# A change to a kernel

A Trainium2 kernel in raw Bass for eight cores. Each change is traced through the code before it is run; then its result is given, and at the end why.

## The inputs

From the reference program:

~~~python
kernel_name = 'mk_sandwich_d1_jaxref_1024_84814b'
def setup_inputs(seed: int = 0):
    np.random.seed(seed)
    _w = jnp.asarray
    def _L0_attn_setup():
        import jax, jax.numpy as jnp
        import numpy as np
        HIDDEN = 1024
        HEADS = 16
        HEAD_DIM = HIDDEN // HEADS
        SCALE = HEAD_DIM ** (-0.5)
        EPS = 1e-06
        key = jax.random.key(seed)
        k1, k2, k3, k4, k5 = jax.random.split(key, 5)
        B, S = (2, 2048)
        std = HIDDEN ** (-0.5)
        return {'x': jax.random.normal(k1, (B, S, HIDDEN), dtype=jnp.float32), 'Wq': jax.random.normal(k2, (HIDDEN, HIDDEN), dtype=jnp.float32) * std, 'Wk': jax.random.normal(k3, (HIDDEN, HIDDEN), dtype=jnp.float32) * std, 'Wv': jax.random.normal(k4, (HIDDEN, HIDDEN), dtype=jnp.float32) * std, 'Wo': jax.random.normal(k5, (HIDDEN, HIDDEN), dtype=jnp.float32) * std}
    _L0_attn_in = _L0_attn_setup()
    def _L0_ffn_setup():
        import jax, jax.numpy as jnp
        import numpy as np
        D_IN, D_HID = (1024, 4096)
        def _ternary(key, shape):
            return jax.random.randint(key, shape, -1, 2).astype(jnp.float32)
        def _tlin(x, w, s):
            return jnp.einsum('bsi,oi->bso', x, w) * s
        key = jax.random.key(seed)
        ks = jax.random.split(key, 12)
        inv = lambda fan: 1.0 / np.sqrt(fan).astype(np.float32)
        return {'x': jax.random.normal(ks[0], (4, 2048, D_IN), dtype=jnp.float32), 'w1_w': _ternary(ks[1], (D_HID, D_IN)), 'w1_s': jax.random.uniform(ks[2], (D_HID,), dtype=jnp.float32) * inv(D_IN), 'w2_w': _ternary(ks[3], (D_HID, D_IN)), 'w2_s': jax.random.uniform(ks[4], (D_HID,), dtype=jnp.float32) * inv(D_IN), 'h1_w': _ternary(ks[5], (D_HID, D_HID)), 'h1_s': jax.random.uniform(ks[6], (D_HID,), dtype=jnp.float32) * inv(D_HID), 'h2_w': _ternary(ks[7], (D_HID, D_HID)), 'h2_s': jax.random.uniform(ks[8], (D_HID,), dtype=jnp.float32) * inv(D_HID), 'w3_w': _ternary(ks[9], (D_IN, D_HID)), 'w3_s': jax.random.uniform(ks[10], (D_IN,), dtype=jnp.float32) * inv(D_HID)}
    _L0_ffn_in = _L0_ffn_setup()
    _d = {
        "L0_attn_x": _L0_attn_in["x"],
        "L0_attn_Wq": _L0_attn_in["Wq"],
        "L0_attn_Wk": _L0_attn_in["Wk"],
        "L0_attn_Wv": _L0_attn_in["Wv"],
        "L0_attn_Wo": _L0_attn_in["Wo"],
        "L0_ffn_w1_w": _L0_ffn_in["w1_w"],
        "L0_ffn_w1_s": _L0_ffn_in["w1_s"],
        "L0_ffn_w2_w": _L0_ffn_in["w2_w"],
        "L0_ffn_w2_s": _L0_ffn_in["w2_s"],
        "L0_ffn_h1_w": _L0_ffn_in["h1_w"],
        "L0_ffn_h1_s": _L0_ffn_in["h1_s"],
        "L0_ffn_h2_w": _L0_ffn_in["h2_w"],
        "L0_ffn_h2_s": _L0_ffn_in["h2_s"],
        "L0_ffn_w3_w": _L0_ffn_in["w3_w"],
        "L0_ffn_w3_s": _L0_ffn_in["w3_s"],
    }
    _x0 = _d["L0_attn_x"]
    _d["L0_attn_x"] = jax.random.normal(jax.random.fold_in(jax.random.key(seed), 1), (2, 8192, 1024), dtype=_x0.dtype)
    del _x0
    return _d
~~~

## The kernel

This version passes the check below. Parts that the changes do not touch are left out, as marked.

~~~python
import numpy as np
from contextlib import ExitStack
import concourse.bass as bass
import concourse.mybir as mybir
from concourse.bass_utils import run_bass_kernel_spmd
F32 = mybir.dt.float32
BF16 = mybir.dt.bfloat16
AF = mybir.ActivationFunctionType
ALU = mybir.AluOpType
D, NH, DH, NCD, DHID, NCH = 1024, 16, 64, 8, 4096, 32
S_ALL, T_OWN = 8192, 2048
QT = 512
NQT = T_OWN // QT
BLK = 512
NBLK = S_ALL // BLK
NKC = S_ALL // 128
CK = 1024
NCK = S_ALL // CK
EPS_LN = 1e-5
EPS_ATT = 1e-6
ATT_SCALE = DH ** -0.5
INV_SQRT2 = 0.7071067811865476
WO0, W12_0, H1_0, H2_0, W3_0, NWB = 0, 2, 18, 50, 82, 90
ENGS = ("pe", "act", "dve", "sy", "gp")
class Item:
    def __init__(self, cost, fn, blk=None, last=False):
        self.w, self.fn, self.blk, self.last = cost, fn, blk, last
class Builder:
    def __init__(self):
        self.nc = bass.Bass("TRN2", target_bir_lowering=False)
        self.ctx = ExitStack()
        self.streams = {e: [] for e in ENGS}
        self.sems, self.cnt = {}, {}
        self.waited = {e: {} for e in ENGS}
    def sem(self, name):
        self.sems[name] = self.ctx.enter_context(self.nc.semaphore(name))
        self.cnt[name] = 0
        return name
    def emit(self, eng, fn, waits=(), inc=None, n=1):
        need = {}
        for s, v in waits:
# ... lines 42 to 49 left out
        def closure(e, fn=fn, wl=wl, h=h, n=n):
            for hw, v in wl:
                e.wait_ge(hw, v)
            fn(e).then_inc(h, n)
        self.streams[eng].append(closure)
        return (inc, self.cnt[inc])
    def dma(self, eng, dst, src, sem, waits=()):
        return self.emit(eng, lambda e: e.dma_start(dst, src), waits, inc=sem, n=16)
    def act(self, out, in_, func, waits, **more):
        return self.emit("act", lambda e: e.activation(out, in_, func, **more), waits)
    def now(self, *engs):
        return [(s, self.cnt[s]) for s in engs if self.cnt[s] > 0]
    def put_off(self, ticks, fn):
        if ticks:
            self.steps.append((self.ticks + ticks, fn))
        else:
            fn()
    def tick(self):
        self.ticks += 1
        due = [fn for t, fn in self.steps if t <= self.ticks]
        self.steps = [(t, fn) for t, fn in self.steps if t > self.ticks]
        for fn in due:
            fn()
    def place(self, name, cols, dtype, off_kb, parts=128):
        off = int(off_kb * 1024)
        t = self.nc.alloc_sbuf_tensor_at(name, [parts, cols], dtype, offset=self.base + off)
        return t
    def tensors(self):
        nc = self.nc
        def din(n, s):
            return nc.dram_tensor(n, s, F32, kind="ExternalInput").ap()
# ... lines 81 to 88 left out
        self.out = nc.dram_tensor("out", [NQT, NCD, 128, QT], F32, kind="ExternalOutput").ap()
        self.K_sc = nc.dram_tensor("K_sc", [NCD, 128, S_ALL], BF16).ap()
        self.V_sc = nc.dram_tensor("V_sc", [NCD, 128, S_ALL], BF16).ap()
        self.Q_sc = nc.dram_tensor("Q_sc", [NQT, NCD, 128, QT], BF16).ap()
        self.y1_sc = nc.dram_tensor("y1_sc", [NQT, NCD, 128, QT], F32).ap()
        self.slab = self.ctx.enter_context(nc.sbuf_tensor("slab", [128, 207 * 1024], mybir.dt.uint8))
        self.base = nc.sbuf_base - 207 * 1024
        P = self.place
# ... lines 97 to 110 left out
        def sm(name, cols, dtype=F32):
            nonlocal small
            t = P(name, cols, dtype, small)
            small += -(-cols * (4 if dtype == F32 else 2) // 32) * 32 / 1024
            return t
        self.onesb = sm("onesb", 128, BF16)
        self.onesf = sm("onesf", 128)
        self.idt = sm("idt", 128)
# ... lines 119 to 123 left out
        self.s3b = sm("s3b", 8)
        self.epsl = sm("epsl", 8)
        self.mva = sm("mva", 2 * NKC)
        self.bns = [sm(f"bns{i}", 12) for i in range(2)]
        self.dg = [sm(f"dg{i}", 128) for i in range(2)]
        o = 43.0
        assert small <= o, small
        b = o
        self.wf = {}
        self.wbf = {n: P(n + "b", NCD * D, BF16, b + 16 * i) for i, n in enumerate(("wq", "wk", "wv"))}
        self.xTb = [P(f"xTb{i}", NCD * BLK, BF16, b + 48 + 8 * i) for i in range(2)]
        self.xrb = [P(f"xrb{i}", D, F32, b + 64 + 4 * i) for i in range(2)]
        self.kblk = [P(f"kblk{i}", NCD * BLK, BF16, b + 72 + 8 * i) for i in range(2)]
        self.vblk = [P(f"vblk{i}", NCD * BLK, BF16, b + 88 + 8 * i) for i in range(2)]
        self.oacc = P("oacc", NCD * QT, F32, b + 104)
        self.rsacc = P("rsacc", NCD // 2 * 1024, F32, b + 120)
        self.rs64 = P("rs64", NCD // 2 * QT, F32, b + 136)
        self.q0 = P("q0", NCD * QT, BF16, b + 152)
        self.qst = [P("qst0", QT, BF16, b + 160), P("qst1", QT, BF16, b + 163)]
        self.Rb = [P("Rb0", QT, F32, b + 161), P("Rb1", QT, F32, 24)]
        self.stgB = P("stgB", NCD * D, F32, b + 88)
        self.stgA = P("stgA", NCD * D, F32, b + 120)
        self.io = [P(f"io{i}", QT, F32, b + 2 * i) for i in range(4)]
        self.y1b = P("y1b", NCD * QT, BF16, b + 8)
        self.ln2 = P("ln2", NCD * QT, BF16, b + 8)
        self.wring = [P(f"wring{i}", 4096, BF16, b + 16 + 8 * i) for i in range(3)]
        self.tmp = [P(f"tmp{i}", QT, F32, b + 40 + 2 * i) for i in range(4)]
        self.asq = P("asq", NCD * 2 * QT, BF16, b + 48)
        self.y1 = P("y1", NCD * QT, F32, b + 48)
        self.kring = [P(f"kring{i}", CK, BF16, b + 64 + 2 * i) for i in range(4)]
        self.fb1 = P("fb1", NCH * QT, BF16, b + 72)
        self.fb2 = P("fb2", NCH * QT, BF16, b + 104)
        self.f = P("f", NCD * QT, BF16, b + 104)
        self.fsq = P("fsq", NCD * QT, BF16, b + 112)
        self.tmp += [P(f"tmp{i}", QT, F32, b + 136 + 2 * (i - 4)) for i in (4, 5)]
        self.y1sq = [P(f"y1sq{i}", QT, BF16, b + (140 + i if i < 4 else 156 + i)) for i in range(NCD)]
        self.vring = [P(f"vring{i}", CK, BF16, b + 144 + 2 * i) for i in range(4)]
        self.lnm = [P(f"lnm{i}", QT, F32, b + 152 + 2 * i) for i in range(2)]
        self.lnr = [P(f"lnr{i}", QT, F32, b + 156 + 2 * i) for i in range(2)]
        self.rsx = P("rsx", QT, F32, b + 154)
        self.xs = [P(f"xs{i}", QT, F32, b + (64 if i < 4 else 136) + 2 * i) for i in range(NCD)]
        self.qst8 = [P(f"qst8_{i}", QT, BF16, 12 + i) for i in range(8)]
        ps = lambda n, c: self.ctx.enter_context(nc.psum_tensor(n, [128, c], F32))
        self.psS = ps("psS", 2048)
        self.psO = ps("psO", 512)
        self.psF = [ps(f"psF{i}", 512) for i in range(3)]
    def semaphores(self):
        names = ["pe", "act", "dve", "gp", "ld_c", "ld_wf0", "ld_wf1", "ld_wf2", "ld_wf3", "ld_wv0", "ld_wv1", "ld_wv2",
                 "ld_wv3", "ld_wq0", "ld_wq1", "ld_wq2", "ld_wq3",
                 "ld_x0", "ld_x1", "ld_r0", "ld_r1", "ld_w0", "ld_w1", "ld_w2",
                 "ld_k0", "ld_k1", "ld_k2", "ld_k3", "ld_v0", "ld_v1", "ld_v2", "ld_v3", "ld_q0", "ld_q1",
                 "ld_i0", "ld_i1", "ld_i2", "ld_i3", "st_k0", "st_k1", "st_v0", "st_v1", "st_q0", "st_q1", "st_q2", "st_q3", "st_q4", "st_q5", "st_q6", "st_q7", "st_y",
                 "st_o0", "st_o1", "st_o2", "st_o3"]
        for s in names:
            self.sem(s)
    def bank(self):
        i = self.fq.pop(0)
        return i, self.f_free[i]
    def give(self, i, waits):
        self.f_free[i] = list(waits)
        self.fq.append(i)
    def tslot(self):
        i = self.tn % 6
        self.tn += 1
        return i, self.t_free[i]
    def start(self):
        E = self.emit
        self.fq, self.f_free = [0, 1, 2], [[], [], []]
        E("gp", lambda e: e.memset(self.onesb[:], 1.0))
        E("gp", lambda e: e.memset(self.onesf[:], 1.0))
        self.ones_ok = [E("gp", lambda e: e.memset(self.epsl[:], EPS_LN))]
        self.xfree = [[], []]
        self.load_x(0)
        toks = {}
        quarter = [slice(i * 2 * D, (i + 1) * 2 * D) for i in range(4)]
        toks["wk"] = [self.dma("sy", self.stgA[:, sl], self.wqkv["wk"][:, sl], f"ld_wf{i}")
                      for i, sl in enumerate(quarter)]
        self.rfree = [[], []]
        self.xr_tok = {}
        for t in range(2):
            self.load_r(t)
        toks["wv"] = [self.dma("sy", self.stgB[:, sl], self.wqkv["wv"][:, sl], f"ld_wv{i}")
                      for i, sl in enumerate(quarter)]
        for src, dst in ((self.s1, self.s1b), (self.s2, self.s2b), (self.hs1, self.hs1b),
                         (self.hs2, self.hs2b), (self.ident, self.idt)):
            self.dma("sy", dst[:], src, "ld_c")
        self.c_ok = [self.dma("sy", self.s3b[:], self.s3, "ld_c")]
        self.w_ok["wk"] = self.fold(self.stgA, self.wbf["wk"], toks["wk"], 0)
        for t in range(2):
            self.stats_tile(t)
        toks["wq"] = [self.dma("sy", self.stgA[:, sl], self.wqkv["wq"][:, sl], f"ld_wq{i}", self.w_ok["wk"])
                      for i, sl in enumerate(quarter)]
        self.load_x(1, toks["wv"][-1:])
        items = self.proj_items(0)
        for it in items[:6]:
            it.fn()
        for t in range(2, 4):
            self.stats_tile(t)
# ... lines 222 to 237 left out
        self.stats_rows(4, 8)
        for src, e_, h_ in ((self.hs1b, self.he1, self.hh1), (self.hs2b, self.he2, self.hh2)):
            E("dve", lambda e, s=src, d=e_: e.tensor_scalar_mul(d[:], s[:], INV_SQRT2), self.c_ok)
            E("dve", lambda e, s=src, d=h_: e.tensor_scalar_mul(d[:], s[:], 0.5), self.c_ok)
    def fold(self, stg, dst, toks, slot):
        o = slot * 1024
        for ic in range(NCD):
            sl = slice(ic * D, (ic + 1) * D)
            cv = self.act(dst[:, sl], stg[:, sl], AF.Copy, [toks[ic // 2]])
            for h in range(2):
                last = self.emit("pe", lambda e, ic=ic, h=h: e.matmul(
                    self.psS[:, o + h * 512:o + h * 512 + 512], self.onesb[:],
                    dst[:, ic * D + h * 512: ic * D + h * 512 + 512],
                    start=(ic == 0), stop=(ic == NCD - 1)), [cv] + self.ones_ok + self.s_free[slot])
        toks = []
        for g in range(4):
            sums = bass.AP(self.psS, o + g * 256, [[2048, 128], [0, NCD], [1, 256]])
            cols = lambda t, g=g: bass.AP(t, g * 256, [[NCD * D, 128], [D, NCD], [1, 256]])
            toks.append(self.emit("dve", lambda e, sums=sums, cols=cols: e.scalar_tensor_tensor(
                cols(dst), sums, -1.0 / D, cols(stg), ALU.mult, ALU.add), [last]))
        self.s_free[slot] = [toks[-1]]
        return toks
    def load_x(self, b, waits=()):
        p = b % 2
        src = self.xT[b if b < NBLK else b - NBLK + 2]
        self.xtok[b] = self.dma("gp", self.xTb[p][:], src, f"ld_x{p}", self.xfree[p] + list(waits))
    def load_r(self, t):
        p = t % 2
        self.xr_tok[t] = self.dma("sy", self.xrb[p][:], self.xr[t], f"ld_r{p}", self.rfree[p])
    def stats_tile(self, t):
        p = t % 2
        E = self.emit
        for h in range(2):
            E("dve", lambda e, h=h: e.bn_stats(self.bns[p][:, h * 6:h * 6 + 6],
                                               self.xrb[p][:, h * 512:h * 512 + 512]), [self.xr_tok[t]])
        self.rfree[p] = self.now("dve")
        if t + 2 < NKC:
            self.load_r(t + 2)
        self.var_ok = E("dve", lambda e: e.bn_aggr(self.mva[:, 2 * t:2 * t + 2], self.bns[p][:, 0:12]),
                        self.now("dve"))
    def stats_rows(self, t0, t1):
        var = bass.AP(self.mva, 2 * t0 + 1, [[2 * NKC, 128], [2, t1 - t0]])
        a = self.act(self.rv[:, t0:t1], var, AF.Ln, [self.var_ok] + self.ones_ok, bias=self.epsl[:, 0:1])
        a = self.act(self.rv[:, t0:t1], self.rv[:, t0:t1], AF.Exp, [a], scale=-0.5)
        d = self.emit("dve", lambda e: e.tensor_scalar_mul(self.rk[:, t0:t1], self.rv[:, t0:t1], ATT_SCALE), [a])
        for t in range(t0, t1):
            self.r_ok[t] = [a, d]
    def proj_items(self, pos):
        E = self.emit
# ... lines 287 to 290 left out
        def k_item(oc):
            bk, fw = self.bank()
            def mm(e):
                for ic in range(NCD):
                    i = e.matmul(self.psF[bk][:], self.wbf["wk"][:, ic * D + oc * 128: ic * D + oc * 128 + 128],
                                 x[:, ic * BLK:(ic + 1) * BLK], start=(ic == 0), stop=(ic == NCD - 1))
                return i
            t = E("pe", mm, [self.xtok[pos], self.w_ok["wk"][oc // 2]] + fw)
            kb = self.kblk[p][:, oc * BLK:(oc + 1) * BLK]
            if pos == 0:
                d = self.act(kb, self.psF[bk][:], AF.Copy, [t])
            else:
                d = E("dve", lambda e: e.tensor_copy(kb, self.psF[bk][:]), [t] + self.kfree[p])
            self.give(bk, [d])
            if oc == NCD - 1:
                self.k_ok[b] = [d]
                dst = bass.AP(self.K_sc.tensor, b * BLK, [[S_ALL, 128], [128 * S_ALL, NCD], [1, BLK]])
                src = bass.AP(self.kblk[p], 0, [[NCD * BLK, 128], [BLK, NCD], [1, BLK]])
                self.k_st[b] = self.dma("sy", dst, src, f"st_k{p}", [d])
        def v_item(tk, oh):
            bk, fw = self.bank()
            tg = b * 4 + tk
            def mm(e):
                for ic in range(NCD):
                    i = e.matmul(self.psF[bk][:], x[:, ic * BLK + tk * 128: ic * BLK + tk * 128 + 128],
                                 self.wbf["wv"][:, ic * D + oh * 512: ic * D + oh * 512 + 512],
                                 start=(ic == 0), stop=(ic == NCD - 1))
                return i
            t = E("pe", mm, [self.xtok[pos], self.w_ok["wv"][2 * oh + 1]] + fw)
            dst = bass.AP(self.vblk[p], (oh * 4) * BLK + tk * 128, [[NCD * BLK, 128], [BLK, 4], [1, 128]])
            src = bass.AP(self.psF[bk], 0, [[512, 128], [128, 4], [1, 128]])
            a = self.act(dst, src, AF.Copy, [t] + self.vfree[p] + self.r_ok[tg], scale=self.rv[:, tg:tg + 1])
            self.give(bk, [a])
            if (tk, oh) == (3, 1):
                self.v_ok[b] = [a]
                dst = bass.AP(self.V_sc.tensor, b * BLK, [[S_ALL, 128], [128 * S_ALL, NCD], [1, BLK]])
                src = bass.AP(self.vblk[p], 0, [[NCD * BLK, 128], [BLK, NCD], [1, BLK]])
                self.v_st[b] = self.dma("sy", dst, src, f"st_v{p}", [a])
                if b >= 2:
                    self.x_done(pos)
        Rb = self.Rb[pos % 2]
        rst = {}
        def r_diag(j):
            tg = b * 4 + j
            i = j % 2
            rst[j] = E("dve", lambda e: e.tensor_scalar_mul(self.dg[i][:], self.idt[:], self.rv[:, tg:tg + 1]),
                       self.c_ok + self.r_ok[tg] + self.dg_free[i])
        def r_mm(j, fw):
            i, bk = j % 2, rst["bk"]
            t = E("pe", lambda e: e.matmul(self.psF[bk][:, j * 128:(j + 1) * 128], self.onesf[:], self.dg[i][:],
                                           start=True, stop=True), [rst[j]] + self.ones_ok + fw)
            self.dg_free[i] = [t]
            return t
        def r_a():
            r_diag(0)
            r_diag(1)
        def r_b():
            rst["bk"], fw = self.bank()
            r_mm(0, fw)
            r_mm(1, fw)
            r_diag(2)
            r_diag(3)
        def r_c():
            r_mm(2, [])
            t = r_mm(3, [])
            a = self.act(Rb[:], self.psF[rst["bk"]][:], AF.Copy, [t] + self.rb_free[pos % 2])
            self.give(rst["bk"], [a])
            self.rb_ok[pos % 2] = [a]
        def q_item(oc):
            bk, fw = self.bank()
            def mm(e):
                for ic in range(NCD):
                    i = e.matmul(self.psF[bk][:], self.wbf["wq"][:, ic * D + oc * 128: ic * D + oc * 128 + 128],
                                 x[:, ic * BLK:(ic + 1) * BLK], start=(ic == 0), stop=(ic == NCD - 1))
                return i
            t = E("pe", mm, [self.xtok[pos], self.w_ok["wq"][oc // 2]] + fw)
            if b == 0:
                d = E("dve", lambda e: e.tensor_mul(self.q0[:, oc * QT:(oc + 1) * QT], self.psF[bk][:], Rb[:]),
                      [t] + self.rb_ok[pos % 2])
                self.q0_ok = [d]
            else:
                i = oc % 2 if pos < NBLK else oc
                dst = (self.qst if pos < NBLK else self.qst8)[i]
                d = E("dve", lambda e: e.tensor_mul(dst[:], self.psF[bk][:], Rb[:]),
                      [t] + self.rb_ok[pos % 2] + self.qst_free[i])
                self.qst_free[i] = [self.dma("sy", self.Q_sc[b, oc], dst[:], f"st_q{i}", [d])]
            self.give(bk, [d])
            self.rb_free[pos % 2] = [d]
# ... lines 379 to 381 left out
        if pos < NBLK:
            for oc in range(NCD):
                items.append(Item(8, lambda oc=oc: k_item(oc)))
            for tk in range(4):
                for oh in range(2):
# ... lines 387 to 392 left out
    def x_done(self, b):
        self.xfree[b % 2] = self.now("pe")
        if b + 2 < NBLK + 2:
            self.load_x(b + 2)
    def att_batch(self, kt, koff, k_w, vt, voff, v_w, q_ap, q_w, kcg, first, last, add, done, evac=None,
                  rs=None):
        E = self.emit
# ... lines 400 to 404 left out
            def mm(e, j=j):
                for h in range(2):
                    i = e.matmul(self.psS[:, j * 1024 + h * 512: j * 1024 + h * 512 + 512],
                                 kt[h * 64:h * 64 + 64, koff + j * 128: koff + j * 128 + 128],
                                 q_ap[h * 64:h * 64 + 64], start=True, stop=True)
                return i
# ... lines 411 to 448 left out
    def att_close(self):
        prev, self.pend = self.pend, None
        if prev is not None:
            prev()
    def adds(self, dst, fresh):
        def add(wt, sig):
            E = self.emit
            if fresh:
                return E("dve", lambda e: e.tensor_tensor(dst, wt[:, 0:1024], wt[:, 1024:2048], ALU.add),
                         [sig[1]] + self.acc_w)
            d = E("dve", lambda e: e.tensor_tensor(dst, dst, wt[:, 0:1024], ALU.add), [sig[0]] + self.now("dve"))
            return E("dve", lambda e: e.tensor_tensor(dst, dst, wt[:, 1024:2048], ALU.add), [sig[1], d])
        return add
    def normalise(self, hp, sums, s_w, o_src, o_w, more=None):
        E = self.emit
        st = {}
        def high():
            st["a"] = self.act(self.rhi[:], sums, AF.Copy, s_w + self.rh_free)
        def low():
            st["d"] = E("dve", lambda e: e.tensor_tensor(self.rlo[:], sums, self.rhi[:], ALU.subtract),
                        [st["a"]] + self.rh_free)
            self.acc_w = [st["a"], st["d"]]
        def total():
            bk, fw = self.bank()
            def mm(e):
                for h in range(2):
                    for s, r in enumerate((self.rhi, self.rlo)):
                        i = e.matmul(self.psF[bk][h * 64:h * 64 + 64, :], self.onesb[:, 0:64],
                                     r[:, h * 512:h * 512 + 512], start=(s == 0), stop=(s == 1))
                return i
# ... lines 479 to 488 left out
        def divide():
            r = E("dve", lambda e: e.reciprocal(self.rec[:], self.rec[:]), [st["r"]])
            r = E("dve", lambda e: e.tensor_mul(self.obuf[:, hp * QT:(hp + 1) * QT], o_src, self.rec[:]),
                  [r] + o_w + self.ob_free)
            self.rec_free = [r]
            self.otmp_free = [r]
            self.ob_ok = [r]
            self.n_norm += 1
        for k, fn in enumerate((high, low, total, divide)):
            self.put_off(k + 1, fn)
    def att0_block(self, b):
        E = self.emit
        p = b % 2
        end = b == NBLK - 1
# ... lines 503 to 507 left out
            def plus(s, ps, t):
                if b == 0:
                    return E("dve", lambda e: e.tensor_copy(s, ps[:]), [t] + self.acc_w)
                return E("dve", lambda e: e.tensor_tensor(s, s, ps[:], ALU.add), [t])
            def evac(t, hp=hp, dst=dst, on_pe=on_pe, o=o, plus=plus):
                if end:
                    finish(t, hp, dst, on_pe, o, plus)
                    return
                self.o_free = [plus(o, self.psO, t)]
                if on_pe:
                    self.give(self.rs_bank, [plus(dst, self.psF[self.rs_bank], t)])
                if hp == NCD - 1:
                    self.vfree[p] = [t, self.v_st[b]]
            def done(t, d, hp=hp):
                if d is not None:
                    self.rs_tok[hp] = [d]
# ... lines 524 to 526 left out
                    def mm(e):
                        for h in range(2):
                            for s, r in enumerate((self.rhi, self.rlo)):
                                i = e.matmul(self.psF[bk][h * 64:h * 64 + 64, :], self.onesb[:, 0:64],
                                             r[:, h * 512:h * 512 + 512], start=False, stop=(s == 1))
                        return i
# ... lines 533 to 562 left out
    def chunk_order(self):
        for q in range(1, NQT):
            for hp in range(NCD):
                for ck in range(NCK):
                    yield q, hp, ck
# ... lines 568 to 574 left out
        ring, src, free = ((self.kring, self.K_sc, self.kr_free) if kind == "k" else
                           (self.vring, self.V_sc, self.vr_free))
        st = self.k_st if kind == "k" else self.v_st
        b1 = (ck + 1) * CK // BLK - 1
        w = free[s] + [st[b1], st[b1 - 1]]
        self.kv_tok[kind, n] = self.dma("sy", ring[s][:], src[hp, :, ck * CK:(ck + 1) * CK], f"ld_{kind}{s}", w)
    def load_q(self, n):
        if n >= (NQT - 1) * NCD:
            return
        q, hp = 1 + n // NCD, n % NCD
        self.q_tok[n] = self.dma("sy", self.qring[n % 2][:], self.Q_sc[q, hp], f"ld_q{n % 2}",
                                 self.qr_free[n % 2] + sum(self.qst_free, []))
    def att_rest(self, n_pe):
        n = 0
        for c, (q, hp, ck) in enumerate(self.chunks):
# ... lines 590 to 592 left out
            for g in range(4):
                kc = ck * 8 + g * 2
                first, last = kc == 0, kc == NKC - 2
                on_pe, n = n < n_pe, n + 1
                def done(t, d, c=c, s=s, g=g, last=last, hp=hp, acc=acc, qn=qn, close=(n == n_pe)):
                    if close:
                        a = self.act(self.rsx[:], self.psF[self.rs_bank][:], AF.Copy, [t])
# ... lines 600 to 622 left out
    def load_w(self):
        if not self.w_order or not self.w_slots:
            return
        blk = self.w_order.pop(0)
        s = self.w_slots.pop(0)
        t = self.dma("gp", self.wring[s][:], self.wb[blk[1]], f"ld_w{s}", self.wr_free[s])
        self.w_at[blk] = (s, t)
    def w_use(self, blk):
        s, t = self.w_at[blk]
        return self.wring[s], [t]
    def w_done(self, blk):
        s, _ = self.w_at.pop(blk)
        self.wr_free[s] = self.now("pe")
        self.w_slots.append(s)
        self.load_w()
    def ln_items(self, a_of, sq_of, ready, k, lag, load):
        E = self.emit
        def sums():
            b0, w0 = self.bank()
            b1, w1 = self.bank()
            def mm(src, bk):
                def fn(e):
                    for c in range(NCD):
                        i = e.matmul(self.psF[bk][:], self.onesb[:], src(c), start=(c == 0), stop=(c == NCD - 1))
                    return i
                return fn
            t0 = E("pe", mm(a_of, b0), ready() + w0)
            t1 = E("pe", mm(sq_of, b1), ready() + w1)
            self.ln_pe = [t1]
            m, r = self.lnm[k], self.lnr[k]
            self.ln_ok[k] = None
            st = {}
            def small():
                d = E("dve", lambda e: e.tensor_scalar_mul(m[:], self.psF[b0][:], 1.0 / D), [t0] + self.mr_free[k])
                self.give(b0, [d])
                d = E("dve", lambda e: e.tensor_mul(r[:], m[:], m[:]), [d])
                d = E("dve", lambda e: e.scalar_tensor_tensor(r[:], self.psF[b1][:], 1.0 / D, r[:],
                                                              ALU.mult, ALU.subtract), [t1, d])
                self.give(b1, [d])
                st["d"] = d
            def rstd():
                a = self.act(r[:], r[:], AF.Ln, [st["d"]], bias=self.epsl[:, 0:1])
                a = self.act(r[:], r[:], AF.Exp, [a], scale=-0.5)
                self.ln_ok[k] = [a, st["d"]]
            self.put_off(lag[0], small)
            self.put_off(lag[1], rstd)
            load()
        def all_steps():
            while self.ln_ok[k] is None:
                self.tick()
        self.ln_ready[k] = all_steps
        return [Item(16, sums)]
    def chain_items(self, q):
        E = self.emit
        items = []
        A = lambda c: self.asq[:, c * 1024: c * 1024 + 512]
        SQ = lambda c: self.asq[:, c * 1024 + 512: c * 1024 + 1024]
        xt_of = {}
        end = q == NQT - 1
        lag = (1, 2) if q else (0, 0)
        xs = (lambda c: self.xs[c]) if end else (lambda c: self.io[c % 4])
        def load_all():
            for c in range(NCD):
                xt_of[c] = self.dma("sy", self.xs[c][:], self.xT[q, :, c * QT:(c + 1) * QT],
                                    f"ld_{'kv'[c // 4]}{c % 4}", self.kr_free[c % 4] + self.vr_free[c % 4])
        def load(c):
            if c < NCD and not end:
                i = c % 4
                xt_of[c] = self.dma("sy", self.io[i][:], self.xT[q, :, c * QT:(c + 1) * QT], f"ld_i{i}",
                                    self.io_free[i])
        def wo_item(oc):
            assert self.n_norm == NCD * (q + 1), (q, self.n_norm)
            blk = (q, WO0 + oc // 4)
            wt, ww = self.w_use(blk)
            bk, fw = self.bank()
            def mm(e):
                for ic in range(NCD):
                    i = e.matmul(self.psF[bk][:], wt[:, (oc % 4) * 1024 + ic * 128:(oc % 4) * 1024 + ic * 128 + 128],
                                 self.obuf[:, ic * QT:(ic + 1) * QT], start=(ic == 0), stop=(ic == NCD - 1))
                return i
            t = E("pe", mm, ww + self.ob_ok + fw)
            if oc == 0 and end:
                load_all()
            if oc % 4 == 3:
                self.w_done(blk)
            def out():
                a = self.act(A(oc), self.psF[bk][:], AF.Copy, [t] + self.asq_free)
                a = self.act(SQ(oc), self.psF[bk][:], AF.Square, [t])
                self.give(bk, [a])
                self.a_ok = [a]
# ... lines 713 to 715 left out
        for oc in range(NCD):
            items.append(Item(8, lambda oc=oc: wo_item(oc), (q, WO0 + oc // 4), oc % 4 == 3))
        items += self.ln_items(A, SQ, lambda: self.a_ok, 0, lag, lambda: [load(c) for c in range(4)])
        def y_item(c):
# ... lines 720 to 722 left out
            xt = xt_of[c]
            ts, tw = self.tslot()
            tt = self.tmp[ts]
            y = self.y1[:, c * QT:(c + 1) * QT]
            d = E("dve", lambda e: e.tensor_sub(tt[:], A(c), self.lnm[0][:]), self.ln_ok[0] + tw)
            d = E("dve", lambda e: e.tensor_mul(tt[:], tt[:], self.lnr[0][:]), [d])
            d = E("dve", lambda e: e.tensor_add(y, tt[:], xs(c)[:]), [d, xt] + self.ln_pe)
            self.t_free[ts] = [d]
            self.io_free[i] = [d]
            self.mr_free[0] = [d]
            load(c + 4)
            self.y_st = d if end else self.dma("sy", self.y1_sc[q, c], y, "st_y", [d])
            def copies():
                a = self.act(self.y1b[:, c * QT:(c + 1) * QT], y, AF.Copy, [d] + self.w12_pe)
                a = self.act(self.y1sq[c][:], y, AF.Square, [d])
                self.y_ok[c] = [a]
            if c == 0:
                self.y_ok = {}
            self.put_off(lag[1], copies)
        for c in range(NCD):
            items.append(Item(0, lambda c=c: y_item(c)))
        def all_y():
            while len(self.y_ok) < NCD:
                self.tick()
            return self.y_ok[NCD - 1]
        items += self.ln_items(lambda c: self.y1b[:, c * QT:(c + 1) * QT],
                               lambda c: self.y1sq[c][:], all_y, 0, lag, lambda: None)
        def l_item(c):
            if c == 0:
                self.ln_ready[0]()
            ts, tw = self.tslot()
            tt = self.tmp[ts]
            d = E("dve", lambda e: e.tensor_sub(tt[:], self.y1[:, c * QT:(c + 1) * QT], self.lnm[0][:]),
                  self.ln_ok[0] + tw)
            d = E("dve", lambda e: e.tensor_mul(self.ln2[:, c * QT:(c + 1) * QT], tt[:], self.lnr[0][:]),
                  [d] + self.ln_pe)
            self.t_free[ts] = [d]
            self.mr_free[0] = [d]
            self.l_ok = [d]
            self.asq_free = [d, self.y_st]
            self.y_all[q] = [self.y_st]
        for c in range(NCD):
            items.append(Item(0, lambda c=c: l_item(c)))
        return items
    def w12_items(self, q):
        E = self.emit
        def item(oc):
            blk = (q, W12_0 + oc // 2)
            wt, ww = self.w_use(blk)
            off = (oc % 2) * 2048
            bks = [self.bank(), self.bank()]
            toks = []
            for k in range(2):
                def mm(e, k=k):
                    for ic in range(NCD):
                        i = e.matmul(self.psF[bks[k][0]][:],
                                     wt[:, off + k * 1024 + ic * 128: off + k * 1024 + ic * 128 + 128],
                                     self.ln2[:, ic * QT:(ic + 1) * QT], start=(ic == 0), stop=(ic == NCD - 1))
                    return i
                toks.append(E("pe", mm, ww + self.l_ok + bks[k][1]))
            if oc % 2 == 1:
                self.w_done(blk)
            s, sw = self.tslot()
            u, uw = self.tslot()
            ba, bb = bks[0][0], bks[1][0]
            a = self.act(self.tmp[s][:], self.psF[ba][:], AF.Sigmoid, [toks[0]] + sw, scale=self.s1b[:, oc:oc + 1])
            d = E("dve", lambda e: e.scalar_tensor_tensor(self.tmp[u][:], self.psF[ba][:], self.s1b[:, oc:oc + 1],
                                                          self.tmp[s][:], ALU.mult, ALU.mult), [a] + uw)
            self.t_free[s] = [d]
            self.give(ba, [d])
            d = E("dve", lambda e: e.scalar_tensor_tensor(
                self.fb1[:, oc * QT:(oc + 1) * QT], self.psF[bb][:], self.s2b[:, oc:oc + 1], self.tmp[u][:],
                ALU.mult, ALU.mult), [toks[1], d] + self.fb1_free)
            self.t_free[u] = [d]
            self.give(bb, [d])
            self.fb1_tok[oc] = [d]
            self.w12_pe = [toks[1]]
        return [Item(6, lambda oc=oc: item(oc), (q, W12_0 + oc // 2), oc % 2 == 1) for oc in range(NCH)]
    def h_items(self, q, which):
        E = self.emit
        base, src, dst, he, hh = ((H1_0, self.fb1, self.fb2, self.he1, self.hh1) if which == 1 else
                                  (H2_0, self.fb2, self.fb1, self.he2, self.hh2))
        items = []
        st = {}
        def item(oc, part):
            blk = (q, base + oc)
            wt, ww = self.w_use(blk)
            if part == 0:
                st["bk"], st["fw"] = self.bank()
            bk = st["bk"]
            rdy = (self.fb1_tok if which == 1 else self.fb2_tok)[part * 8 + 7]
            def mm(e):
                for ic in range(part * 8, part * 8 + 8):
                    i = e.matmul(self.psF[bk][:], wt[:, ic * 128:(ic + 1) * 128], src[:, ic * QT:(ic + 1) * QT],
                                 start=(ic == 0), stop=(ic == NCH - 1))
                return i
            t = E("pe", mm, ww + rdy + (st["fw"] if part == 0 else []))
            if part < 3:
                return
            self.w_done(blk)
            hold = {}
            def erf():
                s, sw = self.tslot()
                a = self.act(self.tmp[s][:], self.psF[bk][:], AF.Erf, [t] + sw, scale=he[:, oc:oc + 1])
                hold["s"], hold["a"] = s, a
            def product():
                s, (u, uw) = hold["s"], self.tslot()
                d = E("dve", lambda e: e.scalar_tensor_tensor(self.tmp[u][:], self.tmp[s][:], 1.0, self.psF[bk][:],
                                                              ALU.add, ALU.mult), [hold["a"]] + uw)
                self.t_free[s] = [d]
                self.give(bk, [d])
                hold["u"], hold["d"] = u, d
            def scaled():
                u = hold["u"]
                w = self.fin_w if which == 1 else []
                a = self.act(dst[:, oc * QT:(oc + 1) * QT], self.tmp[u][:], AF.Copy, [hold["d"]] + w,
                             scale=hh[:, oc:oc + 1])
                self.t_free[u] = [a]
                (self.fb2_tok if which == 1 else self.fb1_tok)[oc] = [a]
            for k, fn in enumerate((erf, product, scaled)):
                self.put_off(k + 1, fn)
        for oc in range(NCH):
            for part in range(4):
                items.append(Item(8, lambda oc=oc, part=part: item(oc, part), (q, base + oc), part == 3))
        return items
    def w3_items(self, q):
        E = self.emit
        items = []
        st = {}
        def item(oc, part):
            blk = (q, W3_0 + oc)
            wt, ww = self.w_use(blk)
            if part == 0:
                st["bk"], st["fw"] = self.bank()
            bk = st["bk"]
            rdy = self.fb1_tok[part * 8 + 7]
            def mm(e):
                for ic in range(part * 8, part * 8 + 8):
                    i = e.matmul(self.psF[bk][:], wt[:, ic * 128:(ic + 1) * 128], self.fb1[:, ic * QT:(ic + 1) * QT],
                                 start=(ic == 0), stop=(ic == NCH - 1))
                return i
            t = E("pe", mm, ww + rdy + (st["fw"] if part == 0 else []))
            if part < 3:
                return
            self.w_done(blk)
            self.fb1_free = [t]
            self.f_ok = None
            def out():
                a = self.act(self.f[:, oc * QT:(oc + 1) * QT], self.psF[bk][:], AF.Copy, [t],
                             scale=self.s3b[:, oc:oc + 1])
                a = self.act(self.fsq[:, oc * QT:(oc + 1) * QT], self.psF[bk][:], AF.Square, [t],
                             scale=self.s3b[:, oc:oc + 1])
                self.give(bk, [a])
                self.f_ok = [a]
            self.put_off(1, out)
        for oc in range(NCD):
            for part in range(4):
                items.append(Item(8, lambda oc=oc, part=part: item(oc, part), (q, W3_0 + oc), part == 3))
        return items
    def final_items(self, q):
        E = self.emit
        F = lambda c: self.f[:, c * QT:(c + 1) * QT]
        yt_of = {}
        end = q == NQT - 1
        def load(c):
            if c < NCD and not end:
                yt_of[c] = self.dma("sy", self.io[c % 4][:], self.y1_sc[q, c], f"ld_i{c % 4}",
                                    self.io_free[c % 4] + self.y_all[q])
        items = self.ln_items(F, lambda c: self.fsq[:, c * QT:(c + 1) * QT], lambda: self.f_ok, 1, (0, 1),
                              lambda: [load(c) for c in range(4)])
        def item(c):
            i = c % 4
            if c == 0:
                self.ln_ready[1]()
            if c >= 2:
                load(c + 2)
            ts, tw = self.tslot()
            tt = self.tmp[ts]
            d = E("dve", lambda e: e.tensor_sub(tt[:], F(c), self.lnm[1][:]), self.ln_ok[1] + tw)
            d = E("dve", lambda e: e.tensor_mul(tt[:], tt[:], self.lnr[1][:]), [d])
            y = self.y1[:, c * QT:(c + 1) * QT] if end else self.io[i][:]
            d = E("dve", lambda e: e.tensor_add(y, tt[:], y), [d] + ([] if end else [yt_of[c]]))
            self.t_free[ts] = [d]
            self.mr_free[1] = [d]
            self.io_free[i] = [self.dma("sy", self.out[q, c], y, f"st_o{i}", [d])]
            self.fin_w = [d] + self.ln_pe
        for c in range(NCD):
            items.append(Item(0, lambda c=c: item(c)))
        return items
    def merge(self, items, att, n):
        alike = not any(i.w for i in items)
        total = len(items) if alike else sum(i.w for i in items)
        done = made = 0
        for it in items:
            it.fn()
            done += 1 if alike else it.w
            while made < n * done // total:
                next(att)
                made += 1
            self.tick()
    def build(self):
        self.tensors()
        self.semaphores()
        self.xtok, self.k_ok, self.v_ok, self.k_st, self.v_st = {}, {}, {}, {}, {}
        self.r_ok = {}
        self.pend, self.steps, self.ticks = None, [], 0
        self.ln_ready = [None, None]
        self.wn = self.tn = self.idn = self.n_norm = 0
        self.s_free, self.w_free, self.o_free = [[], []], [[], [], []], []
        self.t_free = [[] for _ in range(6)]
        self.rh_free = self.rec_free = self.otmp_free = self.ob_free = []
        self.acc_w = []
        self.kfree, self.vfree = [[], []], [[], []]
        self.rb_ok, self.rb_free = [[], []], [[], []]
        self.qst_free = [[] for _ in range(8)]
        self.rs_tok = {}
        self.dg_free = [[], []]
        self.w_ok = {}
        self.start()
        self.acc_w = self.w_ok["wv"] + self.w_ok["wq"]
        spans = {b: (2, 4 * b + 8, 4 * b + 16) for b in range(2, 14, 2)}
        spans[1] = (1, 8, 16)
        todo = []
        for b in range(1, NBLK):
            items = self.proj_items(b)
            if b in spans:
                n, t0, t1 = spans[b]
                todo = [list(range(t0, t1))[i::n] for i in range(n)]
                todo = [list(x) for x in np.array_split(np.arange(t0, t1), n)]
                rows = (t0, t1)
            if todo:
                part = todo.pop(0)
                st = [Item(0, lambda t=int(t): self.stats_tile(t)) for t in part]
                if not todo:
                    st.append(Item(0, lambda r=rows: self.stats_rows(*r)))
                out = []
                for i, it in enumerate(items):
                    out.append(it)
                    lo, hi = i * len(st) // len(items), (i + 1) * len(st) // len(items)
                    out += st[lo:hi]
                items = out
            if b == NBLK - 1:
                kept = [self.proj_items(NBLK), self.proj_items(NBLK + 1)]
                for i, its in enumerate(kept):
                    for j in range(3):
                        items.insert(3 + 6 * i + 2 * j, its[j])
            self.merge(items, self.att0_block(b - 1), 16)
            if b == 14:
                self.chunks = list(self.chunk_order())
                self.kvn, self.kv_tok, self.q_tok = {"k": 0, "v": 0}, {}, {}
                self.kr_free = [self.rfree[0] + self.rfree[1] for _ in range(4)]
                self.vr_free = [list(self.w_ok["wq"]) for _ in range(4)]
                self.qr_free = [[], []]
                for _ in range(4):
                    self.load_kv("k")
                    self.load_kv("v")
                self.load_q(0)
                self.load_q(1)
        pd = self.now("pe")
        self.wr_free = [list(pd) for _ in range(3)]
        self.w_slots, self.w_at = [0, 1, 2], {}
        chain = [self.chain_items(q) for q in range(NQT)]
        last = [self.final_items(q) for q in range(NQT)]
        spans = []
        cur = []
        for q in range(NQT):
            cur += self.mix(self.w12_items(q), last[q - 1] if q else [], 2) + self.h_items(q, 1)
            h2, w3 = self.h_items(q, 2), self.w3_items(q)
            if q == NQT - 1:
                cur += h2 + w3 + last[q]
                break
            wo, ln_a, ys, ln_b, ls = self.parts(chain[q + 1])
            cur += h2[:92]
            spans.append(cur)
            for it in h2[100:] + w3[:24]:
                it.w = 3
            cur = h2[92:100] + wo[:4] + h2[100:104] + wo[4:] + h2[104:112] + ln_a
            cur += self.mix(h2[112:], ys, 2) + w3[:3] + ln_b + self.mix(w3[3:22], ls, 2) + w3[22:]
        spans.append(cur)
        order = []
        for it in chain[0] + sum(spans, []):
            if it.blk is not None and it.blk not in order:
                order.append(it.blk)
        self.w_order = order
        for _ in range(3):
            self.load_w()
        self.merge(kept[0][3:] + kept[1][3:], self.att0_block(NBLK - 1), 16)
        n_pe = 22
        att = self.att_rest(n_pe)
        for _ in range(2):
            next(att)
        p0 = self.now("pe", "act", "dve") + [self.k_st[NBLK - 1], self.k_st[NBLK - 2],
                                             self.v_st[NBLK - 1], self.v_st[NBLK - 2]] + sum(self.qst_free, [])
        self.asq_free = list(p0)
        self.t_free = [list(p0) for _ in range(6)]
        self.io_free = [list(p0) for _ in range(4)]
        self.mr_free = [list(p0), list(p0)]
        self.fb1_free, self.fin_w, self.w12_pe = list(p0), list(p0), list(p0)
        self.ln_ok = [[], []]
        self.y_all, self.fb1_tok, self.fb2_tok = {}, {}, {}
        self.acc_w = list(p0)
        wo, ln_a, ys, ln_b, ls = self.parts(chain[0])
        for part, n in ((wo, 4), (ln_a, 3), (ys, 5), (ln_b, 3), (ls, 5)):
            self.merge(part, att, n)
        per = NKC // 2 * NCD
        for i, part in enumerate(spans):
            self.merge(part, att, per - n_pe if i == 0 else per if i < 3 else 0)
            if i < 3:
                self.put_off(1, self.att_close)
        assert not self.steps
        self.fin = [(s, self.cnt[s]) for s in self.cnt if self.cnt[s] > 0]
    def parts(self, chain):
        return chain[:8], chain[8:9], chain[9:17], chain[17:18], chain[18:]
    def mix(self, main, side, lead):
        out = list(main[:lead])
        n, k = len(main) - lead, 0
        for i, it in enumerate(main[lead:]):
            out.append(it)
            while k < len(side) * (i + 1) // n:
                out.append(side[k])
                k += 1
        return out
    def realize(self):
        fin = [(self.sems[s], v) for s, v in self.fin]
        with self.nc.Block() as blk:
            @blk.tensor
            def _(t):
                for fn in self.streams["pe"]:
                    fn(t)
            @blk.scalar
            def _(s):
                for fn in self.streams["act"]:
                    fn(s)
            @blk.vector
            def _(v):
                for fn in self.streams["dve"]:
                    fn(v)
            @blk.sync
            def _(sy):
                for fn in self.streams["sy"]:
                    fn(sy)
                for h, v in fin:
                    sy.wait_ge(h, v)
            @blk.gpsimd
            def _(g):
                for fn in self.streams["gp"]:
                    fn(g)
        self.ctx.close()
        return self.nc
def build():
    b = Builder()
    b.build()
    return b.realize()
def lay_weights(inputs):
    f32 = lambda n: np.asarray(inputs[n], np.float32)
    def proj(W):
        return np.ascontiguousarray(W.T.reshape(NCD, 128, D).transpose(1, 0, 2).reshape(128, NCD * D))
    def blocks(W, nic, noc):
        return W.T.reshape(nic, 128, noc, 128).transpose(2, 1, 0, 3).reshape(noc, 128, nic * 128)
    wo = blocks(f32("L0_attn_Wo"), NCD, NCD)
    w1 = blocks(f32("L0_ffn_w1_w"), NCD, NCH)
    w2 = blocks(f32("L0_ffn_w2_w"), NCD, NCH)
    wb = np.empty((NWB, 128, 4096), np.float32)
    for g in range(2):
        wb[WO0 + g] = wo[4 * g:4 * g + 4].transpose(1, 0, 2).reshape(128, 4096)
    for g in range(16):
        wb[W12_0 + g] = np.stack([w1[2 * g], w2[2 * g], w1[2 * g + 1], w2[2 * g + 1]], 1).reshape(128, 4096)
    wb[H1_0:H1_0 + 32] = blocks(f32("L0_ffn_h1_w"), NCH, NCH)
    wb[H2_0:H2_0 + 32] = blocks(f32("L0_ffn_h2_w"), NCH, NCH)
# ... lines 1092 to 1112 left out
def kernel(**inputs):
    nc = build()
    maps = lay_inputs(inputs)
    res = run_bass_kernel_spmd(nc, maps, core_ids=list(range(8)))
    out = np.empty((2, S_ALL, D), np.float32)
    for c in range(8):
        b, q = c // 4, c % 4
        o = np.asarray(res.results[c]["out"], np.float32)
        out[b, q * T_OWN:(q + 1) * T_OWN] = o.transpose(0, 3, 1, 2).reshape(T_OWN, D)
    return out
~~~

## The check

Each version is built for the chip and then run in the instruction-level simulator with its race detector on. The run must end, and the outputs must be finite and agree with the reference within bounds. A version can fail by a data race, a semaphore race, a deadlock, NaN or inf, wrong values, a read of memory that it has not written, or a refusal by the build. The simulator fills memory that was never written with NaN and refuses most reads of bytes that still belong to an earlier tile.

## Change 1, to the kernel above

~~~diff
--- before.py
+++ after.py
@@ -173,7 +173,7 @@
                  "ld_x0", "ld_x1", "ld_r0", "ld_r1", "ld_w0", "ld_w1", "ld_w2",
                  "ld_k0", "ld_k1", "ld_k2", "ld_k3", "ld_v0", "ld_v1", "ld_v2", "ld_v3", "ld_q0", "ld_q1",
                  "ld_i0", "ld_i1", "ld_i2", "ld_i3", "st_k0", "st_k1", "st_v0", "st_v1", "st_q0", "st_q1", "st_q2", "st_q3", "st_q4", "st_q5", "st_q6", "st_q7", "st_y",
-                 "st_o0", "st_o1", "st_o2", "st_o3"]
+                 "st_o0", "st_o1", "st_o2", "st_o3", "st_e0", "st_e1", "st_e2", "st_e3", "st_e4", "st_e5"]
         for s in names:
             self.sem(s)
     def bank(self):
@@ -867,13 +867,15 @@
             self.w_done(blk)
             self.fb1_free = [t]
             self.f_ok = None
+            if oc == 0:
+                self.f_tok = {}
             def out():
                 a = self.act(self.f[:, oc * QT:(oc + 1) * QT], self.psF[bk][:], AF.Copy, [t],
                              scale=self.s3b[:, oc:oc + 1])
                 a = self.act(self.fsq[:, oc * QT:(oc + 1) * QT], self.psF[bk][:], AF.Square, [t],
                              scale=self.s3b[:, oc:oc + 1])
                 self.give(bk, [a])
-                self.f_ok = [a]
+                self.f_ok = self.f_tok[oc] = [a]
             self.put_off(1, out)
         for oc in range(NCD):
             for part in range(4):
@@ -909,6 +911,43 @@
         for c in range(NCD):
             items.append(Item(0, lambda c=c: item(c)))
         return items
+    def end_items(self, q):
+        E = self.emit
+        F = lambda c: self.f[:, c * QT:(c + 1) * QT]
+        Y = lambda c: self.y1[:, c * QT:(c + 1) * QT]
+        st = {}
+        def sums(c):
+            if c == 0:
+                st["b0"], w0 = self.bank()
+                st["b1"], w1 = self.bank()
+            else:
+                w0 = w1 = []
+            while c not in self.f_tok:
+                self.tick()
+            for b, src, w in ((st["b0"], self.f, w0), (st["b1"], self.fsq, w1)):
+                t = E("pe", lambda e, b=b, src=src: e.matmul(
+                    self.psF[b][:], self.onesb[:], src[:, c * QT:(c + 1) * QT], start=(c == 0), stop=(c == NCD - 1)),
+                    self.f_tok[c] + w)
+            st["t"] = t
+        def rest():
+            sums(NCD - 1)
+            m, r, mr = self.lnm[1], self.lnr[1], self.lnm[0]
+            b0, b1, t = self.psF[st["b0"]], self.psF[st["b1"]], st["t"]
+            self.act(self.bns[0][:, 0:1], self.epsl[:, 0:1], AF.Ln, self.now("dve"))
+            a = self.act(r[:], b0[:], AF.Square, [t] + self.mr_free[1], scale=1.0 / D)
+            d0 = E("dve", lambda e: e.tensor_scalar_mul(m[:], b0[:], 1.0 / D), [t] + self.mr_free[1])
+            d = E("dve", lambda e: e.scalar_tensor_tensor(r[:], b1[:], 1.0 / D, r[:], ALU.mult, ALU.subtract), [t, a])
+            a = self.act(r[:], r[:], AF.Ln, [d], bias=self.epsl[:, 0:1])
+            a = self.act(r[:], r[:], AF.Exp, [a], scale=-0.5)
+            d = E("dve", lambda e: e.tensor_mul(mr[:], m[:], r[:]), [a, d0] + self.mr_free[0])
+            for c in range(NCD):
+                g = E("gp", lambda e, c=c: e.tensor_tensor(Y(c), Y(c), mr[:], ALU.subtract), [d] + self.y_all[q])
+                ts, tw = self.tslot()
+                tt = self.tmp[ts]
+                v = E("dve", lambda e, c=c, tt=tt: e.tensor_mul(tt[:], F(c), r[:]), [a] + tw)
+                o = E("dve", lambda e, c=c, tt=tt: e.tensor_add(tt[:], tt[:], Y(c)), [v, g])
+                self.t_free[ts] = [self.dma("sy", self.out[q, c], tt[:], f"st_e{ts}", [o])]
+        return [Item(0, lambda c=c: sums(c)) for c in range(NCD - 1)] + [Item(0, rest)]
     def merge(self, items, att, n):
         alike = not any(i.w for i in items)
         total = len(items) if alike else sum(i.w for i in items)
@@ -989,7 +1028,11 @@
             cur += self.mix(self.w12_items(q), last[q - 1] if q else [], 2) + self.h_items(q, 1)
             h2, w3 = self.h_items(q, 2), self.w3_items(q)
             if q == NQT - 1:
-                cur += h2 + w3 + last[q]
+                end = self.end_items(q)
+                cur += h2 + w3[:7]
+                for c in range(NCD - 1):
+                    cur += [end[c]] + w3[7 + 4 * c:11 + 4 * c]
+                cur += [end[-1]]
                 break
             wo, ln_a, ys, ln_b, ls = self.parts(chain[q + 1])
             cur += h2[:92]
~~~

### Trace

1. The hunks in order.
 - `semaphores`: six names `st_e0`..`st_e5` are added.
 - `w3_items`: a dict `self.f_tok` is reset at oc 0 (part 3), and `out` records `self.f_tok[oc]`.
 - New `end_items`: two psF banks accumulate sums of `f` and `fsq`. It touches `lnm[0]`, `lnm[1]`, `lnr[1]`, `bns[0]`, `y1`, `tmp`, `self.out[3]` and `st_e*`, and uses PE, ACT, DVE, gp and sy.
 - `build`: for q = 3, `last[3]` is replaced by end items woven into `w3`.

2. Semaphores. The list grows from 55 names to 61, against the 256 on the core, of which some are reserved. `self.fin` is built from all counts, so the final sync wait covers `st_e*`. This closes.

3. Indices of the weave. `w3` has 32 items, and oc k part 3 is item 4k+3. The order is `w3[:7]`, then `end[0]`, `w3[7:11]`, `end[1]`, `w3[11:15]` and so on. For c = 6 the slice `w3[31:35]` holds only item 31, then `end[-1]` follows. All 32 are emitted, in order, so the weight order in `w_order` is unchanged; end items have `blk` None.

4. Is `f_tok[c]` present when `sums(c)` runs? Item 3 does `put_off(1, out)` and `merge` ticks after each item, so `f_tok[0]` exists after item 3, before `end[0]`. `end[3]` follows item 18 and needs item 15. `end[6]` follows item 30 and needs item 27. `rest` calls `sums(7)` after item 31 and its tick. The reset at oc 0 part 3 precedes every recording for q = 3. The `while` loop never spins without end.

5. Do three banks suffice? The last h2 item queues `product` two ticks later, and that gives its bank back during `w3[0:2]`. At `end[0]`, oc 0 has returned its bank and oc 1 (items 4 to 6) holds one, so `fq` has two entries and both are popped. Item 7 finishes oc 1, and its tick runs `self.give(bk, [a])`. Item 8 then finds that one bank. Each later oc repeats this: part 3, tick, give, part 0. `sums` waits on `w0`/`w1` for c = 0 only, which is enough because nobody else is given those banks.

6. Accumulation. `start=(c == 0)`, `stop=(c == NCD - 1)` runs in b0 and b1, while w3 matmuls go to the third bank. On this chip a first-matmul flag clears bits only in its own bank and quadrants, so the open groups survive. The reads of `f` and `fsq` wait on `f_tok[c]`, whose token is the second activation; the first is earlier on ACT, which is strict FIFO. This closes.

7. Overwrite of `fb2` by `f`. `f` and `fsq` lie at b+104..b+120, inside `fb2`. Each `out` waits for a w3 matmul that follows all h2 matmuls on PE; the Trainium skill states that matmuls complete in program order. No hazard there.

8. The dummy `Ln` writes `bns[0][:, 0:1]` after `self.now("dve")`, which covers every `bn_stats` and `bn_aggr`. `epsl` came from gp and was already waited for on ACT in `stats_rows`. Its value is ln(1e-5), finite.

9. The statistics. Square with `scale=1.0 / D` gives mean squared in `r`. DVE then makes b1/D minus `r`, waiting on `[t, a]`. Ln with `epsl`, then Exp with -0.5, each wait on the one before. `mr` = m·r waits on `[a, d0]` and on `mr_free[0]`. The output is f·r + (y1 − m·r), the same value as before. `mr_free[1]` is the last add of `final_items(2)`, after all its readers of `lnm[1]` and `lnr[1]`.

10. Who reads b0, and when? ACT: `a = self.act(r[:], b0[:], AF.Square, [t] + self.mr_free[1], scale=1.0 / D)`. DVE: `d0 = E("dve", lambda e: e.tensor_scalar_mul(m[:], b0[:], 1.0 / D), [t] + self.mr_free[1])`. The waits are identical: neither names the other's token. Both instructions cover 128 partitions and 512 fp32 of one bank, and both become ready at `t`. ACT first passes the dummy `Ln`, which waits only for earlier DVE work, so that does not order Square against `d0` either.

11. Does a pair of reads count? The Trainium skill's PSUM page says two engines on one bank and quadrant at once raise a collision, ScalarE read with VectorE read included, with wrong data for the readers. It asks for a guard by bank × quadrant. In the printed passing code the paired readers are ordered: `w12_items` has Sigmoid on `ba`, then the DVE product waiting on `[a]`; `h_items` has Erf, then the product waiting on `hold["a"]`. The new pair therefore breaks that discipline. If the detector counts only pairs with a write, it passes over this one.

12. b1: only the DVE `scalar_tensor_tensor` reads it, after `t`. One PSUM tensor input there, the other in SBUF. Legal.

13. The gp subtraction on `y1`. All operands are SBUF fp32, legal on that engine. `y_all[3]` is the DVE token of the last y add. ACT copies that read `y1` precede the final Exp on ACT, and `d` waits on it; the `l_item` reads precede `d` on DVE. Each gp instruction touches its own columns.

14. The output loop. Eight `tslot` calls run over six slots; the seventh and eighth wait on `t_free[ts]`, the DMA of that slot. Each `st_e` has at most one transfer in flight, so no two completions mix. `v` waits on `a` and `tw`, `o` on `v` and `g`, the DMA on `o`. `tmp[4]` and `tmp[5]` at b+136..b+140 do not meet `f`, `lnr` or `y1`.

15. `assert not self.steps`: the last `out` is run by the tick after item 31, and `rest` queues nothing. `emit` is partly left out.

16. Weighing. Banks, indices, arithmetic, output slots and `y1` all close. The one open place is step 10: Square on ACT and `d0` on DVE read bank b0 with nothing between them, at nearly the same moment. No writer is involved, so a detector that needs a write would let the version pass; one that follows the bank rule reports a PSUM conflict. The forecast leans slightly to that report.

Verdict before the run: it fails with a data race (chance of passing: 46 in 100).

### Result

The version failed with a data race.

~~~text
PsumBankConflict: PSUM bank conflict (core 0): DVE READ(psF0) and the earlier Activation READ(psF0) both use PSUM bank 5, partitions 0-31, and nothing orders them: the earlier instruction is Activation instruction #3139 and engine DVE is only synchronized with Activation instructions through #3137.
Prior Instruction I-33675 : ACT Activation out=[dt.float32@lnr1_136_set:[[512, 128], [1, 512]]] in=[dt.float32@psF0_set:[[512, 128], [1, 512]], 0, 0.0009765625, 0] func=ActivationFunctionType.Square  update:S[act]++1
Current Instruction I-41523 : DVE TensorScalarPtr out=[dt.float32@lnm1_134_set:[[512, 128], [1, 512]]] in=[dt.float32@psF0_set:[[512, 128], [1, 512]], 0.0009765625] op0=AluOpType.mult reverse0=False op1=AluOpType.bypass reverse1=False apply_transpose=False is_tensor_scalar_addr=False is_scalar_tensor_tensor=False is_tensor_tensor_scan=False negate_second_output=False  update:S[dve]++1
~~~

## Trying a fix

Step 10 found it: Activation #3139 is the Square reading psF0 (bank 5), and the DVE read is `d0`. DVE's knowledge ends at #3137, likely the last `fsq` activation behind `t`, with the dummy `Ln` as #3138. `d0` must wait on the Square's `a`.

~~~diff
--- before.py
+++ after.py
@@ -936,5 +936,5 @@
             self.act(self.bns[0][:, 0:1], self.epsl[:, 0:1], AF.Ln, self.now("dve"))
             a = self.act(r[:], b0[:], AF.Square, [t] + self.mr_free[1], scale=1.0 / D)
-            d0 = E("dve", lambda e: e.tensor_scalar_mul(m[:], b0[:], 1.0 / D), [t] + self.mr_free[1])
+            d0 = E("dve", lambda e: e.tensor_scalar_mul(m[:], b0[:], 1.0 / D), [t, a] + self.mr_free[1])
             d = E("dve", lambda e: e.scalar_tensor_tensor(r[:], b1[:], 1.0 / D, r[:], ALU.mult, ALU.subtract), [t, a])
             a = self.act(r[:], r[:], AF.Ln, [d], bias=self.epsl[:, 0:1])
~~~

At `d0`, `a` is still the Square's token, so the two reads of `psF0` are ordered. Square does not depend on `d0`, so no cycle arises. Bank b1 has only its DVE reader. No count or space changes. The remaining risk is a later fault in the Pool subtraction or the output slots, hidden by this stop; the trace's steps 13 and 14 close on recount. Chance of passing: 91 in 100.

The patched version passed the check.

The run confirms that ordering `d0` behind the Square ends the report and that no later fault was hidden in the Pool subtraction or the output slots; the patched version was not run on a chip. The patch cures the fault. It gives up only the overlap of the two reads of b0; DVE's next instruction already waited for the Square. The printed code shows no other pair to mend.

## Why change 1 failed

Two plain reads of one PSUM bank and quadrant by two engines need an order between them; a shared wait on the matmul that wrote the bank gives none. The message and the Trainium skill's PSUM page agree on this. A chip would be harmed whenever the reads overlap, which the common wait invites; not run. Before the change, the `ln_items` path escaped because DVE alone read its banks.

The trace in hindsight. The forecast of a failure was right. Step 10 decided it: "The waits are identical: neither names the other's token". Step 11 brought the bank × quadrant rule and the ordered pairs in `w12_items` and `h_items`. Recounted: 55 + 6 = 61 semaphores; `end[3]` after item 18, `end[6]` after item 30; `f` and `fsq` at b+104 to b+120; six slots for eight output tiles. The one doubt left open, "If the detector counts only pairs with a write", is settled: the message reports READ against READ. The page cited in step 11 already answered it for the chip. The pass of the patched version bears out that the places which step 16 lists as closed do close under the check.

To carry over. When a change puts a second engine on a PSUM bank, list every access of that bank by each engine and find, for each pair of two engines that share a quadrant of it, a wait, direct or through other instructions, that orders the two, two plain reads included.
